# A change to a kernel

A Trainium2 kernel in raw Bass for eight cores. Each change is traced through the code before it is run; then its result is given, and at the end why.

## The inputs

From the reference program:

~~~python
kernel_name = 'mk_seq_preln_d1_jaxref_1024_f5beac'
def setup_inputs(seed: int = 0):
    np.random.seed(seed)
    _w = jnp.asarray
    def _L0_attn_setup():
        import jax, jax.numpy as jnp
        import numpy as np
        HEADS = 16
        key = jax.random.key(seed)
        k0, k1, k2, k3 = jax.random.split(key, 4)
        B, S, E, D = (4, 2048, 1024, 64)
        return {'x': jax.random.normal(k0, (B, S, E), dtype=jnp.float32), 'Wq': jax.random.normal(k1, (E, D), dtype=jnp.float32) * E ** (-0.5), 'Wk': jax.random.normal(k2, (E, D), dtype=jnp.float32) * E ** (-0.5), 'Wv': jax.random.normal(k3, (E, D), dtype=jnp.float32) * E ** (-0.5)}
    _L0_attn_in = _L0_attn_setup()
    def _L0_ffn_setup():
        import jax, jax.numpy as jnp
        import numpy as np
        DIM = 1024
        def _reference_tuple_inner(x, W_r, W_k, W_v, mu_r, mu_k):
            B, T, C = x.shape
            x_prev = jnp.concatenate([jnp.zeros((B, 1, C), x.dtype), x[:, :-1, :]], axis=1)
            xr = mu_r * x + (1.0 - mu_r) * x_prev
            xk = mu_k * x + (1.0 - mu_k) * x_prev
            r = jax.nn.sigmoid(jnp.einsum('btc,dc->btd', xr, W_r))
            k = jnp.einsum('btc,dc->btd', xk, W_k)
            k_act = jnp.square(jax.nn.relu(k))
            out = r * jnp.einsum('btc,dc->btd', k_act, W_v)
            new_state = x[:, -1, :]
            return (out, new_state)
        key = jax.random.key(seed)
        ks = jax.random.split(key, 6)
        B, T, C = (8, 2048, DIM)
        x = jax.random.normal(ks[0], (B, T, C), dtype=jnp.float32)
        s = 1.0 / np.sqrt(C)
        W_r = jax.random.uniform(ks[1], (C, C), jnp.float32, -s, s)
        W_k = jax.random.uniform(ks[2], (C, C), jnp.float32, -s, s)
        W_v = jax.random.uniform(ks[3], (C, C), jnp.float32, -s, s)
        mu_r = jax.random.uniform(ks[4], (C,), jnp.float32)
        mu_k = jax.random.uniform(ks[5], (C,), jnp.float32)
        return {'x': x, 'W_r': W_r, 'W_k': W_k, 'W_v': W_v, 'mu_r': mu_r, 'mu_k': mu_k}
    _L0_ffn_in = _L0_ffn_setup()
    _d = {
        "L0_attn_x": _L0_attn_in["x"],
        "L0_attn_Wq": _L0_attn_in["Wq"],
        "L0_attn_Wk": _L0_attn_in["Wk"],
        "L0_attn_Wv": _L0_attn_in["Wv"],
        "L0_ffn_W_r": _L0_ffn_in["W_r"],
        "L0_ffn_W_k": _L0_ffn_in["W_k"],
        "L0_ffn_W_v": _L0_ffn_in["W_v"],
        "L0_ffn_mu_r": _L0_ffn_in["mu_r"],
        "L0_ffn_mu_k": _L0_ffn_in["mu_k"],
    }
    _x0 = _d["L0_attn_x"]
    _d["L0_attn_x"] = jax.random.normal(jax.random.fold_in(jax.random.key(seed), 1), (4, 4096, 1024), dtype=_x0.dtype)
    del _x0
    return _d
~~~

## The kernel

This version passes the check below. Parts that the changes do not touch are left out, as marked.

~~~python
import numpy as np
from contextlib import ExitStack
import concourse.bass as bass
import concourse.mybir as mybir
from concourse.bass_utils import run_bass_kernel_spmd
F32 = mybir.dt.float32
BF16 = mybir.dt.bfloat16
AF = mybir.ActivationFunctionType
ALU = mybir.AluOpType
AX = mybir.AxisListType
S = 4096
C = 1024
D = 64
CT = 8
KT = 32
TT = 32
TOWN = 16
EPS = 1e-5
RC = 1.0 / C
# ... lines 20 to 27 stand in the diff
    for kt in range(4):
        for n in range(4):
            groups[n].append((kt, 512 * n, 512))
    for kt in range(4, 8):
        groups[1].append((kt, 0, 1024))
    for kt in range(8, 12):
        groups[2].append((kt, 0, 1024))
    for kt in range(4, 12):
        groups[3].append((kt, 1024, 1024))
    for kt in range(12, 16):
        for i0 in (0, 1024):
            groups[3].append((kt, i0, 1024))
    for kt in range(16, 20):
        for i0 in (0, 1024):
            groups[4].append((kt, i0, 1024))
    for kt in range(16):
        groups[5].append((kt, 2048, 1024))
    for kt in range(16):
        groups[7].append((kt, 3072, 1024))
    for kt in range(16, 20):
        for i0 in (2048, 3072):
            groups[7].append((kt, i0, 1024))
    for kt in range(20, 32):
# ... lines 51 to 53 left out
def build_program():
    nc = bass.Bass("TRN2", target_bir_lowering=False)
    x_in = nc.dram_tensor("x_in", [S, C], F32, kind="ExternalInput").ap()
    wqk_in = nc.dram_tensor("wqk_in", [128, 8 * 128], F32, kind="ExternalInput").ap()
    wv_in = nc.dram_tensor("wv_in", [128, 8 * D], F32, kind="ExternalInput").ap()
    wr_in = nc.dram_tensor("wr_in", [128, 8 * C], F32, kind="ExternalInput").ap()
    wk_in = nc.dram_tensor("wk_in", [128, 8 * C], F32, kind="ExternalInput").ap()
    wv2_in = nc.dram_tensor("wv2_in", [128, 8 * C], F32, kind="ExternalInput").ap()
# ... lines 62 to 64 left out
    idsw_in = nc.dram_tensor("idsw_in", [128, 256], F32, kind="ExternalInput").ap()
# ... lines 66 to 68 left out
    NU = len(units)
# ... lines 70 to 72 left out
    last_unit = {}
    halo_unit = {}
    ps_after = []
    cnt = 0
    for n, g in enumerate(groups):
        for u in g:
# ... lines 79 to 81 left out
            k_ = pieces.get(u[0], 0)
            ell_col.append(8 * u[0] + k_)
            pieces[u[0]] = k_ + 1
            last_unit[u[0]] = e_
            if u[1] == 3072:
                halo_unit[u[0]] = e_
            cnt += 2 if u[2] == 1024 else 1
# ... lines 89 to 99 stand in the diff
        onesf = e(nc.sbuf_tensor("onesf", [128, 128], F32))
        mhalf = e(nc.sbuf_tensor("mhalf", [128, 2], F32))
        dumb = e(nc.sbuf_tensor("dumb", [128, 4], F32))
        bnst = e(nc.sbuf_tensor("bnst", [128, 4, 12], F32))
        ag = e(nc.sbuf_tensor("ag", [128, TT, 2], F32))
        nmean = e(nc.sbuf_tensor("nmean", [128, TT], F32))
        vpe = e(nc.sbuf_tensor("vpe", [128, TT], F32))
# ... lines 107 to 117 stand in the diff
        negm = e(nc.sbuf_tensor("negm", [128, KT], F32))
        ellp = e(nc.sbuf_tensor("ellp", [128, KT * 8], F32))
        ell = e(nc.sbuf_tensor("ell", [128, KT], F32))
        rell = e(nc.sbuf_tensor("rell", [128, KT], F32))
        hx = e(nc.sbuf_tensor("hx", [128, 16], F32))
        hs = e(nc.sbuf_tensor("hs", [128, 8], F32))
        hz = e(nc.sbuf_tensor("hz", [128, 8], F32))
        junkL = e(nc.sbuf_tensor("junkL", [128, 3, 1024 + KT], BF16))
        vs = e(nc.sbuf_tensor("vs", [128, KT * D], BF16))
# ... lines 127 to 131 left out
        wqk_cm = [nc.sbuf_tensor("wqk", [128, 8, 128], BF16),
                  nc.sbuf_tensor("wv", [128, 8, D], BF16)]
        wqk, wv = opens(wqk_cm)
        closes(wqk_cm)
        xf_cm = [nc.sbuf_tensor("xf", [128, TOWN, D], F32)]
        xf, = [e(cm) for cm in xf_cm]
# ... lines 138 to 140 left out
        x1_cm = [nc.sbuf_tensor("x1", [128, TOWN, C], F32)]
        x1, = [e(cm) for cm in x1_cm]
# ... lines 143 to 147 left out
        r1b_cm = [nc.sbuf_tensor("wr", [128, 8, C], BF16),
                  nc.sbuf_tensor("wk", [128, 8, C], BF16),
                  nc.sbuf_tensor("wv2", [128, 8, C], BF16),
                  nc.sbuf_tensor("z1T", [128, 8, 1040], BF16)]
        wr, wk, wv2, z1T = [e(cm) for cm in r1b_cm]
# ... lines 153 to 155 left out
        r1c_cm = [nc.sbuf_tensor("xr", [128, 8, 512], BF16),
                  nc.sbuf_tensor("z1", [128, 2, C], BF16),
                  nc.sbuf_tensor("z1k", [128, C], BF16),
                  nc.sbuf_tensor("fill1", [128, 448], F32)]
        xr, z1, z1k, _f1 = [e(cm) for cm in r1c_cm]
        r2a_cm = [nc.sbuf_tensor("qk1", [128, S], BF16),
# ... lines 162 to 165 left out
                  nc.sbuf_tensor("v_sb", [128, 4, 2, 4, D], BF16)]
        qk1, qk2, Prot, junk, vT, v_sb = opens(r2a_cm)
        closes(r2a_cm)
        r2b_cm = [nc.sbuf_tensor("dxk", [128, 2, 8, 512], BF16),
                  nc.sbuf_tensor("rr", [128, 4, C], BF16),
                  nc.sbuf_tensor("ka", [128, 8, 512], BF16),
                  nc.sbuf_tensor("tmp", [128, C], F32),
# ... lines 173 to 180 stand in the diff
        closes(tx_cm)
        F.append(e(nc.psum_tensor("F2", [128, 1024], F32)))
        tb_cm = [nc.psum_tensor(f"tb{i}", [128, 8, 128], BF16) for i in range(2)]
        tb = opens(tb_cm)
        closes(tb_cm)
# ... lines 186 to 192 stand in the diff
        D_WV = sem("D_WV")
        D_C = sem("D_C")
        D_X = [sem(f"D_X{s}") for s in range(8)]
        D_ZT = [sem(f"D_ZT{s}") for s in range(8)]
        D_R = [sem(f"D_R{t}") for t in range(TOWN)]
        D_WR = sem("D_WR")
        D_WK = sem("D_WK")
        D_WV2 = sem("D_WV2")
        D_T2 = [sem(f"D_T2{i}") for i in range(2)]
# ... lines 202 to 217 left out
        P_MX = sem("P_MX")
        V_MX = sem("V_MX")
        P_S = sem("P_S")
# ... lines 221 to 238 stand in the diff
        V_XR = sem("V_XR")
        V_XK = sem("V_XK")
        P_R = sem("P_R")
# ... lines 242 to 248 left out
        P_H = sem("P_H")
        V_H = sem("V_H")
        G_H = sem("G_H")
        block = e(nc.Block())
        def own_p(kt):
            return P0[:, kt, :] if kt < 16 else Prot[:, kt % 4, :]
        zt_n = lambda i: 16 * ((i - NPT) // 8 + 1)
# ... lines 256 to 266 stand in the diff
            def load_x(i):
                if i >= 8:
                    sy.wait_ge(G_Z, i - 7)
                sy.dma_start(out=xst[:, i % 8, :],
                             in_=x_in[i * 128:(i + 1) * 128, :]).then_inc(D_X[i % 8], 16)
            def turn_z(i):
                sc = i // 8
                sy.wait_ge(G_Z, i + 1)
                if i % 8 == 0:
                    sy.wait_ge(P_QK, 2 * (sc - 2) + 2)
                    sy.wait_ge(P_V, 2 * (sc - 2) + 2)
                sy.dma_start_transpose(
# ... lines 279 to 285 left out
            load_x(25)
            for i in range(18, 24):
# ... lines 288 to 303 stand in the diff
                        s = x1_n(q + 1, j) - 1
                        t_ = LN2SEQ[s] if s < 16 else 3
                        c0 = 16 + 128 * (t_ % 8)
                        if s < 16:
# ... lines 308 to 314 stand in the diff
                            ).then_inc(D_T2[s % 2], 16)
                for j in range(4):
                    t_ = 4 * FBLK[q] + j
                    for h in range(2 if 4 * q + j == 15 else 1):
                        cs = slice(512 * h, 512 * h + 512) if 4 * q + j == 15 else slice(0, C)
                        sy.wait_ge(V_Y, 4 * q + j + 1 + h)
                        sy.dma_start(out=y_out[t_ * 128:(t_ + 1) * 128, cs],
                                     in_=x1[:, t_, cs]).then_inc(D_Y, 16)
            sy.wait_ge(D_Y, 16 * (TOWN + 1))
        @block.gpsimd
        def _(g):
            g.dma_start(out=idsw[:, :], in_=idsw_in).then_inc(D_ID, 16)
# ... lines 327 to 330 left out
            def scale(a, w, n):
                g.wait_ge(V_ST, 3 * (a + w))
                g.tensor_scalar(nmean[:, a:a + w], ag[:, a:a + w, 0], -1.0, None,
                                ALU.mult).then_inc(G_ST, 1)
                g.tensor_scalar(vpe[:, a:a + w], ag[:, a:a + w, 1], EPS, None,
                                ALU.add).then_inc(G_ST, 1)
                g.wait_ge(G_ST, 3 * n + 2)
                g.tensor_tensor(rstd[:, a:a + w], vpe[:, a:a + w],
                                bass.AP(mhalf, 0, [[2, 128], [0, w]]),
                                ALU.pow).then_inc(G_ST, 1)
                g.wait_ge(G_ST, 3 * n + 3)
            def apply(i):
                if NPT <= i - 8:
                    g.wait_ge(D_ZT[i % 8], zt_n(i - 8))
                elif i >= 8:
                    g.wait_ge(P_T, i - 7)
                g.tensor_scalar(zst[:, i % 8, :], xst[:, i % 8, :],
                                nmean[:, i:i + 1], rstd[:, i:i + 1],
                                ALU.add, ALU.mult).then_inc(G_Z, 1)
# ... lines 350 to 356 left out
            g.wait_ge(G_Z, TT)
            for i in range(TT - 8, TT):
# ... lines 359 to 368 stand in the diff
                g.tensor_tensor(fold[:, 0:512], x1[:, t_, 0:512], x1[:, t_, 512:1024],
                                ALU.add).then_inc(G_XF, 1)
                g.wait_ge(G_XF, n + 1)
                g.tensor_tensor(fold[:, 512:768], fold[:, 0:256], fold[:, 256:512],
                                ALU.add).then_inc(G_XF, 1)
                g.wait_ge(G_XF, n + 2)
                g.tensor_tensor(fold[:, 768:896], fold[:, 512:640], fold[:, 640:768],
                                ALU.add).then_inc(G_XF, 1)
# ... lines 377 to 391 stand in the diff
        @block.vector
        def _(v):
# ... lines 394 to 399 left out
            def stats_b(i):
                v.bn_stats(bnst[:, i % 4, 6:12], xst[:, i % 8, 512:1024]).then_inc(V_ST, 1)
                v.wait_ge(V_ST, 3 * i + 2)
                v.bn_aggr(ag[:, i, :], bnst[:, i % 4, :]).then_inc(V_ST, 1)
# ... lines 404 to 406 left out
            def t_evac(i):
                v.wait_ge(P_T, i + 1)
                v.tensor_copy(zT[:, i // 8, :, (i % 8) * 128:(i % 8 + 1) * 128],
                              tx[i % 2][:, :, :]).then_inc(V_T, 1)
            def qk_evac(n):
                v.wait_ge(P_QK, n + 1)
                v.tensor_copy(qk1[:, n * 512:(n + 1) * 512], tf[0][:, :]).then_inc(V_QK, 1)
            def sw_evac(n):
                v.wait_ge(P_SW, n + 1)
                v.tensor_copy(qk2[:, n * 512:(n + 1) * 512], tf[1][:, :]).then_inc(V_SW, 1)
            def v_evac(sc):
                v.wait_ge(P_V, 2 * sc + 2)
                v.tensor_copy(vT[:, sc % 2, :], tf[1][:, :]).then_inc(V_V, 1)
            def vt_evac(sc):
                v.wait_ge(P_VT, sc + 1)
                v.tensor_copy(v_sb[:, sc, :, :, :],
                              tb[1][:, 0:4, :].rearrange("p m (h d) -> p h m d", d=D)
                              ).then_inc(V_VT, 1)
            def mx(n):
                v.wait_ge(P_MX, n + 1)
                v.reduce_max(negm[:, 4 * n:4 * n + 4],
                             tf[0][:, :].rearrange("p (a b) -> p a b", b=128),
# ... lines 429 to 499 left out
            for kt in range(KT):
                v.wait_ge(A_EXP, last_unit[kt] + 1)
                v.reduce_sum(ell[:, kt:kt + 1], ellp[:, 8 * kt:8 * kt + pieces[kt]],
                             axis=AX.X).then_inc(V_VS, 1)
                v.wait_ge(V_VS, 3 * kt + 1)
                v.reciprocal(rell[:, kt:kt + 1], ell[:, kt:kt + 1]).then_inc(V_VS, 1)
# ... lines 506 to 513 stand in the diff
                v.wait_ge(G_XF, 4 * t_ + 4)
                v.tensor_tensor(
                    x1[:, t_, :], x1[:, t_, :],
                    bass.AP(out_tok, t_ * D, [[TOWN * D, 128], [0, 16], [1, D]]),
# ... lines 518 to 560 stand in the diff
            def mix_d(c0, w, o, q, n_d):
                v.tensor_tensor(dxk[:, q % 2, :, o:o + w], z1T[:, :, c0:c0 + w],
                                z1T[:, :, c0 - 1:c0 + w - 1], ALU.subtract).then_inc(V_D, 1)
                v.wait_ge(V_D, n_d)
            def mix_r(c0, w, o, q):
                for ct in range(CT):
# ... lines 567 to 573 stand in the diff
                for ct in range(CT):
# ... lines 575 to 599 stand in the diff
                    v.wait_ge(P_H, 3)
                    v.wait_ge(V_H, 3)
                    v.reduce_sum(hs[:, 0:2],
                                 tf[1][:, 0:16].rearrange("p (a b) -> p a b", b=8),
                                 axis=AX.X).then_inc(V_H, 1)
                    v.wait_ge(V_H, 4)
                    v.tensor_scalar(hs[:, 5:7], hs[:, 0:2], RC, None,
                                    ALU.mult).then_inc(V_H, 1)
                    v.wait_ge(V_H, 5)
                    v.tensor_tensor(hs[:, 2:3], hs[:, 5:6], hs[:, 5:6],
                                    ALU.mult).then_inc(V_H, 1)
                    v.wait_ge(V_H, 6)
# ... lines 612 to 617 stand in the diff
                    ln2_x1(6)
                    ln2_x1(7)
                    ln2_x1(8)
                    ln2_stats(2)
                    ln2_shift(2)
                if q == 1:
                    for s in range(9, 13):
                        ln2_x1(s)
                if q == 2:
                    for s in range(13, 16):
                        ln2_x1(s)
                    v.wait_ge(G_H, 1)
                    v.tensor_scalar(hz[:, :], hx[:, 0:8], hs[:, 5:6], hs[:, 4:5],
                                    ALU.subtract, ALU.mult).then_inc(V_H, 1)
                    v.wait_ge(V_H, 8)
                    v.tensor_scalar(z1T[:, :, 15], hz[:, :], hmask[:, 0:1], None,
                                    ALU.mult).then_inc(V_H, 1)
                    v.wait_ge(V_H, 9)
                if q < 3:
# ... lines 637 to 639 left out
                        v.wait_ge(P_K, 4 * q)
                    for h in range(2):
# ... lines 642 to 648 stand in the diff
                    t_ = 4 * FBLK[q] + j
                    v.wait_ge(P_F, 4 * q + j + 1)
# ... lines 651 to 653 left out
                    if 4 * q + j < 15:
                        v.tensor_tensor(tmp[:, :], F[(8 + j) % 3][:, :], rr[:, j, :],
                                        ALU.mult).then_inc(V_TMP, 1)
                        v.wait_ge(V_TMP, 4 * q + j + 1)
                        v.tensor_tensor(x1[:, t_, :], x1[:, t_, :], tmp[:, :],
                                        ALU.add).then_inc(V_Y, 1)
                    else:
                        for h in range(2):
                            cs = slice(512 * h, 512 * h + 512)
                            v.wait_ge(P_F, 16 + h)
                            v.tensor_tensor(tmp[:, cs], F[(8 + j) % 3][:, cs], rr[:, j, cs],
                                            ALU.mult).then_inc(V_TMP, 1)
# ... lines 666 to 680 stand in the diff
            swap = idsw[:, 128:256]
            def T(i):
# ... lines 683 to 685 left out
                elif i >= 2:
                    t.wait_ge(A_T, i - 1)
                for ct in range(CT):
                    ins = t.transpose(tx[i % 2][:, ct, :],
                                      zst[:, i % 8, ct * 128:(ct + 1) * 128], ident)
                ins.then_inc(P_T, 1)
            def QK(n):
# ... lines 693 to 696 left out
                elif n < 4:
# ... lines 698 to 703 left out
                for ct in range(CT):
                    ins = t.matmul(tf[0][:, :], wqk[:, ct, :],
                                   zT[:, (n // 2) % 2, ct, (n % 2) * 512:(n % 2 + 1) * 512],
                                   start=(ct == 0), stop=(ct == CT - 1),
                                   skip_group_check=True)
                ins.then_inc(P_QK, 1)
            def SW(n):
# ... lines 711 to 713 left out
                elif n:
                    t.wait_ge(V_VT, n // 2)
                t.matmul(tf[1][:, :], swap, qk1[:, n * 512:(n + 1) * 512],
                         start=True, stop=True, skip_group_check=True).then_inc(P_SW, 1)
            def MX(n):
# ... lines 719 to 723 left out
                for a in range(4):
                    kt = 4 * n + a
                    ins = t.matmul(tf[0][:, a * 128:(a + 1) * 128],
                                   kk[h, kt * 128:(kt + 1) * 128], qq[h, 0:512:4],
                                   start=True, stop=True, skip_group_check=True,
                                   tile_position=(64 if n else 0, 0))
                ins.then_inc(P_MX, 1)
            def VP(sc):
# ... lines 732 to 734 left out
                for ct in range(CT):
                    for h in range(2):
                        ins = t.matmul(tf[1][64 * h:64 * h + 64, :], wv[:, ct, :],
                                       zT[:, sc % 2, ct, h * 512:(h + 1) * 512],
                                       start=(ct == 0), stop=(ct == CT - 1),
                                       skip_group_check=True, tile_position=(0, 64 * h))
                        if ct == CT - 1:
                            ins.then_inc(P_V, 1)
            def VT(sc):
                t.wait_ge(V_V, sc + 1)
                for m in range(4):
                    ins = t.transpose(tb[1][:, m, :],
                                      vT[:, sc % 2, m * 128:(m + 1) * 128], ident)
                ins.then_inc(P_VT, 1)
            def fill(u_):
                kt, i0, w = units[u_]
                if u_ in g_first:
                    t.wait_ge(V_SW, g_first[u_] + 1)
                if u_ == NF2:
                    t.wait_ge(V_T, NPT - NA)
                if f_prev[u_] >= 0:
                    t.wait_ge(A_EXP, f_prev[u_] + 1)
                f = F[f_of[u_]]
                t.matmul(f[:, 0:512], qk2[0:64, kt * 128:(kt + 1) * 128],
                         qk1[0:64, i0:i0 + 512], start=True, stop=True,
                         skip_group_check=True, tile_position=(0, 0)).then_inc(P_S, 1)
                if w == 1024:
                    t.matmul(f[:, 512:1024], qk1[64:128, kt * 128:(kt + 1) * 128],
                             qk2[64:128, i0 + 512:i0 + 1024], start=True, stop=True,
# ... lines 764 to 776 stand in the diff
                for _ in range(n):
                    fill(begun)
                    begun += 1
# ... lines 780 to 849 left out
            MX(7)
            scores(1)
# ... lines 852 to 900 stand in the diff
                                       wr[:, ct, hh * 512:(hh + 1) * 512],
                                       start=(ct == 0), stop=(ct == CT - 1),
# ... lines 903 to 911 stand in the diff
                    t.wait_ge(A_RL, 4 * q + 1)
# ... lines 913 to 918 stand in the diff
                                       start=(ct == 0), stop=(ct == CT - 1),
                                       skip_group_check=True)
                ins.then_inc(P_K, 1)
            def V(q, j):
                if j == 0:
                    t.wait_ge(A_RL, 4 * q + 3)
                    t.wait_ge(A_KA, 4 * q + 4)
                    if q == 0:
                        t.wait_ge(D_WV2, 16)
# ... lines 928 to 934 left out
                for i in range(16):
                    dt, hh = (i % 8, i // 8) if last else (i // 2, i % 2)
                    ins = t.matmul(F[(8 + j) % 3][:, hh * 512:(hh + 1) * 512],
                                   ka[:, dt, j * 128:(j + 1) * 128],
                                   wv2[:, dt, hh * 512:(hh + 1) * 512],
                                   start=(dt == 0), stop=(dt == CT - 1),
# ... lines 941 to 948 stand in the diff
            for q in range(4):
                if q >= 1:
                    R(q, 0)
                    R(q, 1)
                    R(q, 2)
                for k_ in range(4):
# ... lines 955 to 972 stand in the diff
                if q == 0:
                    t.wait_ge(V_C, 2)
                    t.wait_ge(V_H, 3)
                    t.matmul(tf[1][:, 0:16], onesf[:, :], hx[:, :], start=True, stop=True,
                             skip_group_check=True).then_inc(P_H, 1)
        @block.scalar
        def _(sc):
            sc.wait_ge(V_C, 3)
            sc.activation(dumb[:, 1:2], dumb[:, 0:1], AF.Exp)
            def t_evac(i):
                sc.wait_ge(P_T, i + 1)
                sc.activation(zT[:, i // 8, :, (i % 8) * 128:(i % 8 + 1) * 128],
                              tx[i % 2][:, :, :], AF.Copy).then_inc(A_T, 1)
            def exps(u_):
                kt, i0, w = units[u_]
# ... lines 988 to 994 stand in the diff
                    dst = junk[:, u_ % 3, :]
                else:
                    dst = junkL[:, u_ % 3, 31 - kt:31 - kt + 1024]
                sc.wait_ge(P_S, ps_after[u_])
                sc.activation(dst, F[f_of[u_]][:, 0:w], AF.Exp, bias=negm[:, kt:kt + 1],
                              accum_out=ellp[:, ell_col[u_]:ell_col[u_] + 1]
                              ).then_inc(A_EXP, 1)
            for i in range(NA):
# ... lines 1003 to 1039 stand in the diff
                    sc.wait_ge(V_TMP, 4 * (q - 1) + j + 1)
                f = F[j % 3] if j < 3 else F[1]
                sc.activation(rr[:, j, :], f[:, :], AF.Sigmoid).then_inc(A_SIG, 1)
            def relu_sq(q, k_):
                sc.wait_ge(P_K, 4 * q + k_ + 1)
                sc.activation(rl[:, k_ % 2, :], F[k_ % 3][:, :], AF.Relu).then_inc(A_RL, 1)
                if q >= 1 and k_ == 0:
                    sc.wait_ge(P_F, 4 * q)
# ... lines 1048 to 1065 stand in the diff
            for q in range(4):
                if q >= 1:
                    sig(q, 0)
# ... lines 1069 to 1071 left out
                if nx:
                    ln2_apply(nx[0])
                relu_sq(q, 0)
                if nx:
                    ln2_apply(nx[1])
                relu_sq(q, 1)
                if nx:
                    ln2_apply(nx[2])
                relu_sq(q, 2)
                if nx and nx[3] < 16:
                    ln2_apply(nx[3])
# ... lines 1083 to 1085 left out
def kernel(L0_attn_x, L0_attn_Wq, L0_attn_Wk, L0_attn_Wv,
# ... lines 1087 to 1101 left out
    wr, wk, wv2 = rows(Wr.T), rows(Wkf.T), rows(Wvf.T)
    mu_sb = np.ascontiguousarray(
        np.concatenate([mur.reshape(8, 128).T, muk.reshape(8, 128).T], axis=1))
    ident = np.eye(128, dtype=np.float32)
# ... lines 1106 to 1130 left out
~~~

## The check

Each version is built for the chip and then run in the instruction-level simulator with its race detector on. The run must end, and the outputs must be finite and agree with the reference within bounds. A version can fail by a data race, a semaphore race, a deadlock, NaN or inf, wrong values, a read of memory that it has not written, or a refusal by the build. The simulator fills memory that was never written with NaN and refuses most reads of bytes that still belong to an earlier tile.

## Change 1, to the kernel above

~~~diff
--- before.py
+++ after.py
@@ -20,8 +20,10 @@
 NPT = 16
 NA = 8
 NF2 = 20
+NB = 64
 FBLK = [1, 2, 3, 0]
 LN2SEQ = [3] + list(range(4, 16)) + [0, 1, 2]
+LN2OUT = [3, 4, 5, 6, 7, 0, 1, 2] + list(range(8, 16))
 _PROGRAM_CACHE = {}
 def unit_order():
     groups = [[], [], [], [], [], [], [], []]
@@ -89,11 +91,22 @@
             ps_after.append(cnt)
     f_of = [u % 2 if u < NF2 else (u - NF2 + 2) % 3 for u in range(NU)]
     f_prev = [max([p for p in range(u) if f_of[p] == f_of[u]], default=-1) for u in range(NU)]
+    out_after = {}
+    out_pos = {}
+    for u in range(NB, NU):
+        ready = [k for k in range(KT) if k not in out_pos and last_unit[k] + 4 <= u]
+        if ready and (u - NB) % 2 == 0:
+            kt = min([k for k in ready if k >= 16], default=ready[0])
+            out_after[u] = kt
+            out_pos[kt] = len(out_pos)
+    for kt in range(KT):
+        if kt not in out_pos:
+            out_pos[kt] = len(out_pos)
+    out_seq = sorted(out_pos, key=out_pos.get)
     ctx = ExitStack()
     e = ctx.enter_context
     with ctx:
         idsw = e(nc.sbuf_tensor("idsw", [128, 256], BF16))
-        identf = e(nc.sbuf_tensor("identf", [128, 128], F32))
         mu = e(nc.sbuf_tensor("mu", [128, 16], F32))
         hmask = e(nc.sbuf_tensor("hmask", [128, 1], F32))
         xh = e(nc.sbuf_tensor("xh", [128, 8], F32))
@@ -107,11 +120,7 @@
         rstd = e(nc.sbuf_tensor("rstd", [128, TT], F32))
         so = e(nc.sbuf_tensor("so", [128, TOWN], F32))
         sp = e(nc.sbuf_tensor("sp", [128, TOWN], F32))
-        mo = e(nc.sbuf_tensor("mo", [128, TOWN], F32))
-        mean2 = e(nc.sbuf_tensor("mean2", [128, TOWN], F32))
         nmean2 = e(nc.sbuf_tensor("nmean2", [128, TOWN], F32))
-        sm2 = e(nc.sbuf_tensor("sm2", [128, TOWN], F32))
-        var2 = e(nc.sbuf_tensor("var2", [128, TOWN], F32))
         vpe2 = e(nc.sbuf_tensor("vpe2", [128, TOWN], F32))
         rstd2 = e(nc.sbuf_tensor("rstd2", [128, TOWN], F32))
         nmr2 = e(nc.sbuf_tensor("nmr2", [128, TOWN], F32))
@@ -173,8 +182,8 @@
                   nc.sbuf_tensor("out_tok", [128, TOWN, D], F32),
                   nc.sbuf_tensor("rl", [128, 2, 1024], BF16)]
         dxk, rr, ka, tmp, out_tok, rl = [e(cm) for cm in r2b_cm]
-        outT = tmp
         w8 = tmp[:, 0:512].rearrange("p (a d) -> p a d", d=D)
+        od8 = tmp[:, 512:1024].rearrange("p (a d) -> p a d", d=D)
         F = [e(nc.psum_tensor(f"F{i}", [128, 1024], F32)) for i in range(2)]
         tx_cm = [nc.psum_tensor(f"tx{i}", [128, 8, 128], BF16) for i in range(2)]
         tx = opens(tx_cm)
@@ -186,7 +195,7 @@
         tf_cm = [nc.psum_tensor(f"tf{i}", [128, 512], F32) for i in range(2)]
         tf = opens(tf_cm)
         closes(tf_cm)
-        acc = e(nc.psum_tensor("acc", [128, 1024], F32))
+        acc = e(nc.psum_tensor("acc", [128, TOWN, D], F32))
         sem = lambda name: e(nc.semaphore(name))
         D_ID = sem("D_ID")
         D_WQK = sem("D_WQK")
@@ -221,18 +230,17 @@
         A_EXP = sem("A_EXP")
         V_VS = sem("V_VS")
         P_O = sem("P_O")
-        A_OT = sem("A_OT")
-        V_OT = sem("V_OT")
-        P_OTT = sem("P_OTT")
         A_TOK = sem("A_TOK")
         G_XF = sem("G_XF")
         V_X1 = sem("V_X1")
+        G_X1 = sem("G_X1")
         V_ST2 = sem("V_ST2")
         R_ST2 = sem("R_ST2")
         V_NM = sem("V_NM")
         A_SD = sem("A_SD")
         A_Z1 = sem("A_Z1")
         P_T2 = sem("P_T2")
+        V_T2 = sem("V_T2")
         A_T2 = sem("A_T2")
         G_C0 = sem("G_C0")
         V_D = sem("V_D")
@@ -256,11 +264,14 @@
         def vkt(kt):
             return v_sb[:, kt // 8, (kt // 4) % 2, kt % 4, :]
         c_blk = lambda q: 16 + 512 * (FBLK[q] % 2)
-        xr_n = lambda q, j: min(j + 1, 3) if q == 0 else 2 * q + 2 + j // 2
+        xr_n = lambda q, j: 8 + j if q == 0 else 2 * q + 10 + j // 2
+        xk_n = lambda q: 8 + q
         LN2GRP = [(3, 8), (8, 16), (0, 3)]
         ln2_grp = lambda t_: 0 if 3 <= t_ < 8 else 1 if t_ >= 8 else 2
         x1_n = lambda q, j: 2 + 4 * q + j
-        NP2 = 5
+        NP2 = 3
+        GX1 = {1: 1, 3: 2, 4: 3}
+        vx1_n = lambda s: s + 1 - sum(p < s for p in GX1)
         t2_n = lambda s: 16 * ((s - NP2) // 2 + 1)
         @block.sync
         def _(sy):
@@ -288,16 +299,20 @@
                 turn_z(i)
             for i in range(26, TT):
                 load_x(i)
-            sy.dma_start(out=identf[:, :], in_=idsw_in[:, 0:128]).then_inc(D_C, 16)
             sy.dma_start(out=mu[:, :], in_=mu_in).then_inc(D_C, 16)
             sy.dma_start(out=hmask[:, :], in_=hmask_in).then_inc(D_C, 16)
             sy.dma_start(out=xh[:, :], in_=xh_in).then_inc(D_C, 16)
             for i in range(24, TT):
                 turn_z(i)
             for t_ in range(TOWN):
-                sy.wait_ge(P_O, 4 * (t_ + 1))
+                sy.wait_ge(P_O, out_pos[t_] + 1)
                 sy.dma_start(out=x1[:, t_, :],
                              in_=x_in[t_ * 128:(t_ + 1) * 128, :]).then_inc(D_R[t_], 16)
+            for s in range(NP2, 5):
+                c0 = 16 + 128 * (LN2SEQ[s] % 8)
+                sy.wait_ge(A_Z1, s + 1)
+                sy.dma_start_transpose(out=z1T[:, :, c0:c0 + 128],
+                                       in_=z1[:, s % 2, :]).then_inc(D_T2[s % 2], 16)
             for q in range(4):
                 if q < 3:
                     for j in range(4):
@@ -308,7 +323,8 @@
                             sy.wait_ge(A_Z1, s + 1)
                         else:
                             sy.wait_ge(D_T2[s % 2], t2_n(s - 2))
-                        sy.wait_ge(V_XK, q)
+                        if q >= 1:
+                            sy.wait_ge(V_XK, xk_n(q - 1))
                         sy.dma_start_transpose(
                             out=z1T[:, :, c0:c0 + 128],
                             in_=z1[:, s % 2, :] if s < 16 else z1k[:, :]
@@ -359,10 +375,6 @@
                 g.wait_ge(D_ZT[i % 8], zt_n(i))
             g.dma_start(out=wr[:, :, :].rearrange("p a b -> p (a b)"),
                         in_=wr_in).then_inc(D_WR, 16)
-            g.dma_start(out=wk[:, :, :].rearrange("p a b -> p (a b)"),
-                        in_=wk_in).then_inc(D_WK, 16)
-            g.dma_start(out=wv2[:, :, :].rearrange("p a b -> p (a b)"),
-                        in_=wv2_in).then_inc(D_WV2, 16)
             for t_ in range(TOWN):
                 g.wait_ge(D_R[t_], 16)
                 n = 4 * t_
@@ -377,15 +389,29 @@
                 g.wait_ge(G_XF, n + 3)
                 g.tensor_tensor(xf[:, t_, :], fold[:, 768:832], fold[:, 832:896],
                                 ALU.add).then_inc(G_XF, 1)
+                if t_ == 4:
+                    g.dma_start(out=wk[:, :, :].rearrange("p a b -> p (a b)"),
+                                in_=wk_in).then_inc(D_WK, 16)
+                if t_ == 8:
+                    g.dma_start(out=wv2[:, :, :].rearrange("p a b -> p (a b)"),
+                                in_=wv2_in).then_inc(D_WV2, 16)
+            g.wait_ge(A_TOK, 1)
+            for s in GX1:
+                t_ = LN2SEQ[s]
+                g.wait_ge(G_XF, 4 * t_ + 4)
+                g.tensor_tensor(
+                    x1[:, t_, :], x1[:, t_, :],
+                    bass.AP(out_tok, t_ * D, [[TOWN * D, 128], [0, 16], [1, D]]),
+                    ALU.add).then_inc(G_X1, 1)
             for i in (1, 2):
                 a, b = LN2GRP[i]
-                g.wait_ge(V_ST2, 11 * i + 11)
+                g.wait_ge(V_ST2, 7 * i + 6)
                 g.wait_ge(R_ST2, i)
                 g.tensor_tensor(rstd2[:, a:b], vpe2[:, a:b],
                                 bass.AP(mhalf, 0, [[2, 128], [0, b - a]]),
                                 ALU.pow).then_inc(R_ST2, 1)
-            g.wait_ge(A_T2, 5)
-            g.wait_ge(V_XK, 1)
+            g.wait_ge(D_T2[0], t2_n(4))
+            g.wait_ge(V_XK, xk_n(0))
             g.tensor_copy(z1T[:, :, 15:16], z1T[:, :, 1039:1040]).then_inc(G_C0, 1)
             g.wait_ge(V_H, 7)
             g.tensor_tensor(hs[:, 4:5], hs[:, 3:4], mhalf[:, 0:1], ALU.pow).then_inc(G_H, 1)
@@ -506,8 +532,6 @@
                 v.wait_ge(V_VS, 3 * kt + 2)
                 v.tensor_scalar(vs[:, kt * D:(kt + 1) * D], vkt(kt),
                                 rell[:, kt:kt + 1], None, ALU.mult).then_inc(V_VS, 1)
-            v.wait_ge(P_O, 4 * KT)
-            v.tensor_copy(outT[:, 512:1024], acc[:, 512:1024]).then_inc(V_OT, 1)
             def ln2_x1(s):
                 t_ = LN2SEQ[s]
                 v.wait_ge(D_R[t_], 16)
@@ -518,43 +542,33 @@
                     ALU.add).then_inc(V_X1, 1)
             def ln2_stats(i):
                 a, b = LN2GRP[i]
-                n = 11 * i
+                n = 7 * i
                 o = out_tok[:, a:b, :]
                 w = w8[:, 0:b - a, :]
+                od = od8[:, 0:b - a, :]
                 v.reduce_sum(so[:, a:b], o, axis=AX.X).then_inc(V_ST2, 1)
                 if i:
                     v.wait_ge(V_ST2, n)
-                v.scalar_tensor_tensor(w, o, 8.0, xf[:, a:b, :],
+                v.scalar_tensor_tensor(w, xf[:, a:b, :], 0.125, o,
                                        ALU.mult, ALU.add).then_inc(V_ST2, 1)
                 v.wait_ge(V_ST2, n + 1)
-                v.tensor_scalar(mo[:, a:b], so[:, a:b], 1.0 / D, None,
-                                ALU.mult).then_inc(V_ST2, 1)
-                v.wait_ge(V_ST2, n + 2)
-                v.tensor_tensor(w, w, o, ALU.mult).then_inc(V_ST2, 1)
+                v.scalar_tensor_tensor(od, bass.AP(so, a, [[TOWN, 128], [1, b - a], [0, D]]),
+                                       -1.0 / D, o, ALU.mult, ALU.add).then_inc(V_ST2, 1)
                 v.wait_ge(V_ST2, n + 3)
-                v.tensor_tensor(mean2[:, a:b], mo[:, a:b], ag[:, a:b, 0],
-                                ALU.add).then_inc(V_ST2, 1)
+                v.tensor_tensor(w, w, od, ALU.mult).then_inc(V_ST2, 1)
                 v.wait_ge(V_ST2, n + 4)
                 v.reduce_sum(sp[:, a:b], w, axis=AX.X).then_inc(V_ST2, 1)
                 v.wait_ge(V_ST2, n + 5)
-                v.tensor_tensor(sm2[:, a:b], mean2[:, a:b], ag[:, a:b, 0],
-                                ALU.add).then_inc(V_ST2, 1)
-                v.wait_ge(V_ST2, n + 6)
-                v.scalar_tensor_tensor(var2[:, a:b], sp[:, a:b], 2.0 * RC, ag[:, a:b, 1],
+                v.scalar_tensor_tensor(vpe2[:, a:b], sp[:, a:b], 1.0 / D, vpe[:, a:b],
                                        ALU.mult, ALU.add).then_inc(V_ST2, 1)
-                v.wait_ge(V_ST2, n + 7)
-                v.tensor_tensor(sm2[:, a:b], sm2[:, a:b], mo[:, a:b],
-                                ALU.mult).then_inc(V_ST2, 1)
-                v.tensor_scalar(nmean2[:, a:b], mean2[:, a:b], -1.0, None,
-                                ALU.mult).then_inc(V_ST2, 1)
-                v.wait_ge(V_ST2, n + 9)
-                v.scalar_tensor_tensor(vpe2[:, a:b], var2[:, a:b], EPS, sm2[:, a:b],
-                                       ALU.add, ALU.subtract).then_inc(V_ST2, 1)
+                v.scalar_tensor_tensor(nmean2[:, a:b], so[:, a:b], -1.0 / D, ag[:, a:b, 0],
+                                       ALU.mult, ALU.subtract).then_inc(V_ST2, 1)
             def ln2_shift(i):
                 a, b = LN2GRP[i]
                 if i == 0:
                     v.wait_ge(A_SD, 1)
                     v.reciprocal(rstd2[:, a:b], vpe2[:, a:b]).then_inc(R_ST2, 1)
+                v.wait_ge(V_ST2, 7 * i + 7)
                 v.wait_ge(R_ST2, i + 1)
                 v.tensor_tensor(nmr2[:, a:b], nmean2[:, a:b], rstd2[:, a:b],
                                 ALU.mult).then_inc(V_NM, 1)
@@ -567,7 +581,8 @@
                     ins = v.scalar_tensor_tensor(
                         xr[:, ct, o:o + w], dxk[:, q % 2, ct, o:o + w], mu[:, ct:ct + 1],
                         z1T[:, ct, c0 - 1:c0 + w - 1], ALU.mult, ALU.add)
-                ins.then_inc(V_XR, 1)
+                    if ct == CT - 1 or q == 0 and o == 0:
+                        ins.then_inc(V_XR, 1)
             def mix_k(q):
                 c0 = c_blk(q)
                 v.wait_ge(V_XR, xr_n(q, 3))
@@ -575,25 +590,34 @@
                     ins = v.scalar_tensor_tensor(
                         dxk[:, q % 2, ct, :], dxk[:, q % 2, ct, :], mu[:, 8 + ct:9 + ct],
                         z1T[:, ct, c0 - 1:c0 + 511], ALU.mult, ALU.add)
-                ins.then_inc(V_XK, 1)
+                    if ct == CT - 1 or q == 0:
+                        ins.then_inc(V_XK, 1)
             v.wait_ge(A_TOK, 1)
-            ln2_x1(0)
-            v.wait_ge(A_TOK, 2)
-            v.wait_ge(G_XF, 4 * TOWN)
+            v.wait_ge(G_XF, 4 * 8)
             ln2_stats(0)
             ln2_shift(0)
-            for s in range(1, 5):
-                ln2_x1(s)
-            v.wait_ge(D_C, 64)
-            v.wait_ge(A_T2, 2)
+            v.wait_ge(P_H, 2)
+            v.tensor_copy(hs[:, 7:8], F[0][:, 0:1]).then_inc(V_H, 1)
+            ln2_x1(0)
+            ln2_x1(2)
+            v.wait_ge(P_T2, 1)
+            v.tensor_copy(z1T[:, :, c_blk(0):c_blk(0) + 128], tx[1][:, :, :]).then_inc(V_T2, 1)
+            v.wait_ge(P_T2, 2)
+            v.tensor_copy(z1T[:, :, c_blk(0) - 1:c_blk(0)],
+                          tx[0][:, :, 127:128]).then_inc(V_T2, 1)
+            v.wait_ge(D_C, 48)
+            v.wait_ge(V_T2, 2)
             mix_d(c_blk(0), 128, 0, 0, 1)
             mix_r(c_blk(0), 128, 0, 0)
-            v.wait_ge(A_T2, 3)
+            v.wait_ge(A_T2, 1)
             mix_d(c_blk(0) + 128, 128, 128, 0, 2)
             mix_r(c_blk(0) + 128, 128, 128, 0)
-            v.wait_ge(A_T2, 5)
-            mix_d(c_blk(0) + 256, 256, 256, 0, 3)
-            mix_r(c_blk(0) + 256, 256, 256, 0)
+            v.wait_ge(D_T2[1], t2_n(3))
+            mix_d(c_blk(0) + 256, 128, 256, 0, 3)
+            mix_r(c_blk(0) + 256, 128, 256, 0)
+            v.wait_ge(D_T2[0], t2_n(4))
+            mix_d(c_blk(0) + 384, 128, 384, 0, 4)
+            mix_r(c_blk(0) + 384, 128, 384, 0)
             for q in range(4):
                 mix_k(q)
                 if q == 1:
@@ -612,6 +636,14 @@
                     v.scalar_tensor_tensor(hs[:, 3:4], hs[:, 6:7], EPS, hs[:, 2:3],
                                            ALU.add, ALU.subtract).then_inc(V_H, 1)
                 if q == 0:
+                    v.wait_ge(V_H, 1)
+                    v.tensor_scalar(hx[:, 0:8], xh[:, :], hs[:, 7:8], None,
+                                    ALU.add).then_inc(V_H, 1)
+                    v.wait_ge(V_H, 2)
+                    v.tensor_tensor(hx[:, 8:16], hx[:, 0:8], hx[:, 0:8],
+                                    ALU.mult).then_inc(V_H, 1)
+                    v.wait_ge(A_TOK, 3)
+                    v.wait_ge(G_XF, 4 * TOWN)
                     ln2_stats(1)
                     ln2_x1(5)
                     ln2_shift(1)
@@ -642,7 +674,7 @@
                         c0 = c_blk(q + 1) + 256 * h
                         for s in (x1_n(q + 1, 2 * h) - 1, x1_n(q + 1, 2 * h + 1) - 1):
                             v.wait_ge(D_T2[s % 2], t2_n(s))
-                        mix_d(c0, 256, 256 * h, q + 1, 4 + 2 * q + h)
+                        mix_d(c0, 256, 256 * h, q + 1, 5 + 2 * q + h)
                         v.wait_ge(P_R, 4 * q + 2 * h + 2)
                         mix_r(c0, 256, 256 * h, q + 1)
                 for j in range(4):
@@ -666,15 +698,6 @@
                             v.wait_ge(V_TMP, 16 + h)
                             v.tensor_tensor(x1[:, t_, cs], x1[:, t_, cs], tmp[:, cs],
                                             ALU.add).then_inc(V_Y, 1)
-                    if q == 0 and j == 0:
-                        v.wait_ge(P_H, 2)
-                        v.tensor_copy(hs[:, 7:8], tf[0][:, 0:1]).then_inc(V_H, 1)
-                        v.wait_ge(V_H, 1)
-                        v.tensor_scalar(hx[:, 0:8], xh[:, :], hs[:, 7:8], None,
-                                        ALU.add).then_inc(V_H, 1)
-                        v.wait_ge(V_H, 2)
-                        v.tensor_tensor(hx[:, 8:16], hx[:, 0:8], hx[:, 0:8],
-                                        ALU.mult).then_inc(V_H, 1)
         @block.tensor
         def _(t):
             ident = idsw[:, 0:128]
@@ -764,13 +787,13 @@
                              skip_group_check=True, tile_position=(64, 0)).then_inc(P_S, 1)
             def out_mm(kt):
                 t.wait_ge(V_VS, 3 * kt + 3)
-                for w in (0, 2, 1, 3):
-                    half = w // 2
-                    t.matmul(acc[64 * half:64 * half + 64, (w % 2) * 512:(w % 2 + 1) * 512],
-                             vs[:, kt * D:(kt + 1) * D],
-                             own_p(kt)[:, w * 512:(w + 1) * 512],
-                             start=(kt == 0), stop=(kt == KT - 1), skip_group_check=True,
-                             tile_position=(0, 64 * half)).then_inc(P_O, 1)
+                for i, t_ in enumerate(LN2OUT):
+                    ins = t.matmul(acc[:, t_, :], own_p(kt)[:, t_ * 128:(t_ + 1) * 128],
+                                   vs[:, kt * D:(kt + 1) * D],
+                                   start=(kt == out_seq[0] and i % 8 == 0), stop=(kt == KT - 1),
+                                   skip_group_check=True)
+                    if i == 15 or kt == KT - 1 and i == 7:
+                        ins.then_inc(P_O, 1)
             begun = 0
             def scores(n):
                 nonlocal begun
@@ -852,49 +875,47 @@
             VP(3)
             scores(2)
             VT(3)
-            nxt = begun
-            done = 0
+            assert begun == NB
             t.wait_ge(V_MX, 8)
             t.wait_ge(V_VT, 4)
-            while nxt < NU:
-                fill(nxt)
-                if done < KT and last_unit[done] + 4 <= nxt:
-                    out_mm(done)
-                    done += 1
-                nxt += 1
-            for kt in range(done, KT):
+            for u_ in range(NB, NU):
+                fill(u_)
+                if u_ in out_after:
+                    out_mm(out_after[u_])
+            for kt in out_seq[len(out_after):]:
                 out_mm(kt)
             t.wait_ge(A_EXP, NU)
-            t.wait_ge(D_C, 64)
-            for j in range(8):
-                if j == 0:
-                    t.wait_ge(A_OT, 1)
-                if j == 4:
-                    t.wait_ge(V_OT, 1)
-                ins = t.transpose(F[0][:, j * 128:(j + 1) * 128],
-                                  outT[:, j * 128:(j + 1) * 128], identf[:, :])
-                if j % 4 == 3:
-                    ins.then_inc(P_OTT, 1)
-            def T2(s):
-                if s >= 2:
-                    t.wait_ge(A_T2, s - 1)
-                t.wait_ge(A_Z1, s + 1)
+            for kt in range(KT):
+                for h in range(2):
+                    ins = t.matmul(F[0][64 * h:64 * h + 64, 0:1],
+                                   vs[:, kt * D:(kt + 1) * D],
+                                   junkL[:, halo_unit[kt] % 3, 1054 - kt:1055 - kt],
+                                   start=(kt == 0), stop=(kt == KT - 1),
+                                   skip_group_check=True,
+                                   tile_position=(0, 64 * h))
+                    if kt == KT - 1:
+                        ins.then_inc(P_H, 1)
+            def T2(s, n, to):
+                t.wait_ge(A_Z1, n)
                 for ct in range(CT):
                     src = (z1k[:, ct * 128:(ct + 1) * 128] if s == 0
                            else z1[:, s % 2, ct * 128:(ct + 1) * 128])
-                    ins = t.transpose(tb[s % 2][:, ct, :], src, ident)
+                    ins = t.transpose(to[:, ct, :], src, ident)
                 ins.then_inc(P_T2, 1)
             def R(q, j):
-                t.wait_ge(V_XR, xr_n(q, j))
                 if q == 0 and j == 0:
                     t.wait_ge(D_WR, 16)
-                    t.wait_ge(A_TOK, 2)
+                    t.wait_ge(V_H, 1)
+                else:
+                    t.wait_ge(V_XR, xr_n(q, j))
                 if j < 3 and q >= 1:
                     t.wait_ge(V_TMP, 4 * (q - 1) + j + 2)
                 if j == 3:
                     t.wait_ge(A_RL, 4 * q + 2)
                 f = F[j % 3] if j < 3 else F[1]
                 for ct in range(CT):
+                    if q == 0 and j == 0:
+                        t.wait_ge(V_XR, ct + 1)
                     for hh in range(2):
                         ins = t.matmul(f[:, hh * 512:(hh + 1) * 512],
                                        xr[:, ct, j * 128:(j + 1) * 128],
@@ -903,9 +924,10 @@
                                        skip_group_check=True)
                 ins.then_inc(P_R, 1)
             def K(q, k_):
-                t.wait_ge(V_XK, q + 1)
                 if q == 0 and k_ == 0:
                     t.wait_ge(D_WK, 16)
+                else:
+                    t.wait_ge(V_XK, xk_n(q) if q else 8)
                 if k_ < 3:
                     t.wait_ge(A_SIG, 4 * q + k_ + 1)
                 else:
@@ -913,6 +935,8 @@
                 for dd in range(2):
                     dt = 2 * k_ + dd
                     for ct in range(CT):
+                        if q == 0 and k_ == 0 and dd == 0:
+                            t.wait_ge(V_XK, ct + 1)
                         ins = t.matmul(F[k_ % 3][:, dd * 512:(dd + 1) * 512],
                                        wk[:, ct, dt * 128:(dt + 1) * 128],
                                        dxk[:, q % 2, ct, :],
@@ -941,8 +965,10 @@
                                    skip_group_check=True)
                     if i == 15 or last and i == 7:
                         ins.then_inc(P_F, 1)
-            for s in range(NP2):
-                T2(s)
+            T2(1, 1, tx[1])
+            T2(0, 2, tx[0])
+            t.wait_ge(A_TOK, 3)
+            T2(2, 3, tb[0])
             R(0, 0)
             R(0, 1)
             R(0, 2)
@@ -955,18 +981,6 @@
                     K(q, k_)
                 R(q, 3)
                 V(q, 0)
-                if q == 0:
-                    t.wait_ge(A_T2, NP2)
-                    for kt in range(KT):
-                        for h in range(2):
-                            ins = t.matmul(tf[0][64 * h:64 * h + 64, 0:1],
-                                           vs[:, kt * D:(kt + 1) * D],
-                                           junkL[:, halo_unit[kt] % 3, 1054 - kt:1055 - kt],
-                                           start=(kt == 0), stop=(kt == KT - 1),
-                                           skip_group_check=True,
-                                           tile_position=(0, 64 * h))
-                            if kt == KT - 1:
-                                ins.then_inc(P_H, 1)
                 V(q, 1)
                 V(q, 2)
                 V(q, 3)
@@ -988,7 +1002,7 @@
                 if u_ in g_first:
                     sc.wait_ge(V_MX, g_first[u_] + 1)
                 if i0 == 0 and kt >= 20:
-                    sc.wait_ge(P_O, 4 * (kt - 3))
+                    sc.wait_ge(P_O, out_pos[kt - 4] + 1)
                 if i0 < 2048:
                     dst = own_p(kt)[:, i0:i0 + w]
                 elif i0 == 2048:
@@ -1003,37 +1017,29 @@
                 t_evac(i)
             for u_ in range(NU):
                 exps(u_)
-            sc.wait_ge(P_O, 4 * KT)
-            sc.activation(outT[:, 0:512], acc[:, 0:512], AF.Copy).then_inc(A_OT, 1)
             sc.activation(dumb[:, 2:3], dumb[:, 0:1], AF.Sqrt)
-            for h in range(2):
-                sc.wait_ge(P_OTT, h + 1)
-                sc.activation(
-                    out_tok[:, :, :].rearrange("p (h j) d -> p h j d",
-                                               h=2)[:, :, 4 * h:4 * h + 4, :],
-                    F[0][:, 512 * h:512 * h + 512].rearrange("p (j h d) -> p h j d", h=2, d=D),
-                    AF.Copy).then_inc(A_TOK, 1)
+            sc.wait_ge(P_O, KT)
+            sc.activation(out_tok[:, 3:8, :], acc[:, 3:8, :], AF.Copy).then_inc(A_TOK, 1)
+            sc.activation(out_tok[:, 0:3, :], acc[:, 0:3, :], AF.Copy).then_inc(A_TOK, 1)
+            sc.wait_ge(P_O, KT + 1)
+            sc.activation(out_tok[:, 8:16, :], acc[:, 8:16, :], AF.Copy).then_inc(A_TOK, 1)
             def ln2_apply(s):
                 t_ = LN2SEQ[s]
-                sc.wait_ge(V_X1, s + 1)
+                if s in GX1:
+                    sc.wait_ge(G_X1, GX1[s])
+                else:
+                    sc.wait_ge(V_X1, vx1_n(s))
                 sc.wait_ge(V_NM, ln2_grp(t_) + 1)
-                if 3 <= s < NP2 + 2:
-                    sc.wait_ge(P_T2, s - 1)
-                elif s >= NP2 + 2:
+                if s == 3:
+                    sc.wait_ge(P_T2, 1)
+                elif s == 4:
+                    sc.wait_ge(P_T2, 3)
+                elif s > 4:
                     sc.wait_ge(D_T2[s % 2], t2_n(s - 2))
                 sc.activation(z1k[:, :] if s == 0 else z1[:, s % 2, :], x1[:, t_, :],
                               AF.Identity,
                               bias=nmr2[:, t_:t_ + 1],
                               scale=rstd2[:, t_:t_ + 1]).then_inc(A_Z1, 1)
-            def t2_evac(s):
-                c0 = 16 + 128 * (LN2SEQ[s] % 8)
-                sc.wait_ge(P_T2, s + 1)
-                if s == 0:
-                    sc.activation(z1T[:, :, 527:528], tb[0][:, :, 127:128],
-                                  AF.Copy).then_inc(A_T2, 1)
-                else:
-                    sc.activation(z1T[:, :, c0:c0 + 128], tb[s % 2][:, :, :],
-                                  AF.Copy).then_inc(A_T2, 1)
             def sig(q, j):
                 sc.wait_ge(P_R, 4 * q + j + 1)
                 if q >= 1:
@@ -1048,18 +1054,16 @@
                 sc.wait_ge(A_RL, 4 * q + k_ + 1)
                 sc.activation(ka[:, 2 * k_:2 * k_ + 2, :].rearrange("p a b -> p (a b)"),
                               rl[:, k_ % 2, :], AF.Square).then_inc(A_KA, 1)
-            sc.wait_ge(V_ST2, 11)
+            sc.wait_ge(V_ST2, 6)
             sc.activation(vpe2[:, 3:8], vpe2[:, 3:8], AF.Sqrt).then_inc(A_SD, 1)
+            ln2_apply(1)
             ln2_apply(0)
-            ln2_apply(1)
-            t2_evac(0)
             ln2_apply(2)
-            t2_evac(1)
             ln2_apply(3)
-            t2_evac(2)
+            sc.wait_ge(P_T2, 3)
+            sc.activation(z1T[:, :, c_blk(0) + 128:c_blk(0) + 256], tb[0][:, :, :],
+                          AF.Copy).then_inc(A_T2, 1)
             ln2_apply(4)
-            t2_evac(3)
-            t2_evac(4)
             sig(0, 0)
             sig(0, 1)
             sig(0, 2)
~~~

### Trace

1. The diff in order.
 - Constants: `NB`, `LN2OUT`, and an `out_after`/`out_pos`/`out_seq` order for `out_mm`.
 - SBUF: `identf`, `mo`, `mean2`, `sm2`, `var2`, `outT` go; `od8` is the second half of `tmp`.
 - PSUM: `acc` becomes `[128, TOWN, D]`.
 - Semaphores: `A_OT`, `V_OT`, `P_OTT` go; `G_X1`, `V_T2` arrive; `xr_n`, `xk_n`, `NP2`, `vx1_n` are renumbered.
 - Sync: `D_C` loses one DMA, the x1 reloads wait on `out_pos`, and s = 3, 4 become DMA transposes.
 - Pool: `wk`/`wv2` loads move, and three x1 adds are new.
 - Vector: new statistics, halo, copies from `tx`, and per-ct increments.
 - PE: token-major `out_mm`, halo into `F[0]`, T2 into `tx`/`tb[0]`.
 - ACT: out_tok straight from `acc`, reordered applies.

2. The order of `out_mm`. The printed groups give 4, 8, 8, 20, 8, 16 units, so 64 precede the 3072 units. kt 0..15 then end at 64..79 and kt 16..19 at 81, 83, 85, 87. With four units for each kt from 20 (that loop body is left out), the ends are 91..135 and NU is 136. The sequence is u=68→0, 70→1, …, 84→8, 86→16, 88→17, 90→18, 92→19, 94→9, 96→20, 98→10, 100→21, …, 118→15, 120→26, 124→27, 128→28, 132→29. kt 30 and 31 stay for the tail. The order starts with 0 and ends with 31. `assert begun == NB` fits 64; some `scores` calls are left out.

3. Can this order deadlock? `exps` for kt=20 is unit 88 and needs `out_mm(16)`, issued after `fill(86)`. kt=24 is unit 104 and needs `out_mm(20)` after `fill(96)`; kt=31 is unit 132 and needs `out_mm(27)` after `fill(124)`. Each fill waits only for an older exp. `last_unit` rises with kt, so vector's in-order loop, which feeds `V_VS, 3 * kt + 3`, does not hold back a kt chosen early. No cycle appears.

4. Accumulation in `acc`. Tiles 0–7 occupy one 2 KiB bank and 8–15 the next. `start` falls on t=3 and t=8 of kt=0, the first matmul in each bank. The Trainium skill's PSUM page says such a matmul clears the written-bits of the whole bank over the quadrants written, and later groups on disjoint columns then overwrite. All 128 partitions are written, so stale data under tiles 4..7, 0..2 and 9..15 is overwritten. The earlier users of these banks are closed by `V_MX, 8` and `V_VT, 4`.

5. P_O. Each kt gives one increment; kt=31 gives an extra one after i=7. `P_O, KT` = 32 therefore means bank 0 finished (tiles 3–7, 0–2), and 33 both banks. ACT reads bank 0 while PE writes bank 1, so there is no bank clash. The x1 reload waits `out_pos[t_] + 1`, which means that P0 slot has been consumed. out_mm(31) also waited for vector's last `A_EXP`, unit 135, so ACT's out_tok and vector's `tmp` come after every junk write.

6. Operand meaning. lhsT is own_p's 128 query columns and rhs is vs `[128, 64]`, giving token × D, the layout out_tok wants.

7. Statistics. The variance sum is Σ(o + 0.125·xf)(o − mo)/64 + var + eps. 2/1024 equals 0.125/64, and `vpe` already holds var + EPS. `nmean2` is −so/64 − mean. There are seven increments: od waits n+1, the product n+3, sp n+4, vpe2 n+5. ACT uses 6, Pool 13 and 20, the shift 7i+7. `od8` needs at most 8·64 = 512 columns, which fits. Group reuse of `w` waits n; od is rewritten after that, and the values agree.

8. Pool's adds: s = 1, 3, 4 are tiles 4, 6, 7, within out_tok 3:8, covered by `A_TOK, 1`. The reloads and folds are covered by `G_XF`. Vector's sequence 0, 2, 5, 6… gives vx1_n 1, 2, 3, 4, and `G_X1` gives 1, 2, 3. Vector's later `x1 += tmp` on these tiles follows D_T2/P_T2 waits that imply the apply and so the Pool write.

9. T2 buffers. Does `tx`, which shares F2, hold live scores? PE waited `A_EXP, NU`. R(0,2) rewrites F2 after `V_XR` 10, which vector raises after `V_T2, 2`. `tb[0]` lies over acc; `A_TOK, 3` precedes its write. The halo's F[0] is read before `V_H` 1, and R(0,0) waits for that. The later tf[1] matmul comes after A_TOK 3 too.

10. z1 slots. ACT order is 1, 0, 2, 3, 4. T2 takes A_Z1 1, 2, 3. s=3 overwrites z1[1] after P_T2 1; s=4 overwrites z1[0] after P_T2 3. Sync's s=3 and 4 wait A_Z1 4 and 5 and write columns 784 and 912. `t2_n` is 16 for s=3 and 4, 32 for 5 and 6, 112 for 15 and 16. s=5 waits its slot's earlier transpose, so no count mixes two transfers in flight.

11. Column 527, the block-0 halo, is overwritten by s=8's transpose, and sync no longer waits at q=0 (the old wait was for 0). Apply(8) needs `vx1_n(8)` = 6, raised by ln2_x1(8). Vector issues that after mix_k(0), and before it waits `V_ST2` and `R_ST2` for later work. mix_k's last increment is V_XK 8. Vector's queue is strict FIFO by the skill, and a chain through `A_Z1, 9` follows. The overwrite is held.

12. Mix counts. q=0 gives V_XR 8, 9, 10, 11 and V_XK 8. Later quarters give 12, 13, … = `2 * q + 10 + j // 2` and 9, 10, 11. V_D runs 1..4, then 5 + 2q + h. R(0,0) and K(0,0) step `ct + 1`; K's dd=1 follows all eight waits.

13. Start-up chain. ACT raises A_TOK 3, vector runs stats 0, ACT takes the sqrt, V_NM 1 follows, Pool finishes folds and G_X1 1, and apply(1) runs. Vector's `P_H, 2` needs only exps and out_mm. R_ST2 alternates vector, Pool, Pool; Pool's second wait, V_ST2 13, comes after mix_k(0), which needs only s ≤ 4. D_C now has three DMAs = 48, as waited. V_H runs 1, 2, 3 before PE's third P_H. No wait lacks its increment.

14. The forecast is a pass. The riskiest new access is the single `start` per acc bank together with ACT's early bank-0 read, closed by the whole-bank clear and `kt == KT - 1 and i == 7`. What remains uncertain is in left-out lines and column 527.

Verdict before the run: it passes the check (chance of passing: 83 in 100).

### Result

The version passed the check. It also gave the right result on a Trainium2 chip.

## Why change 1 passed

A near version failed with a data race:

~~~text
PsumBankConflict: PSUM bank conflict (core 0): Activation READ(acc) and the earlier PE WRITE(acc) both use PSUM bank 6, partitions 0-31, and nothing orders them: the earlier instruction is PE instruction #1080 and engine Activation is only synchronized with PE instructions through #1069.
Prior Instruction I-2722 :  PE Matmult out=[dt.float32@acc_set+128:[[1024, 128], [1, 64]]] in=[dt.bfloat16@vs_set+1984:[[2048, 128], [1, 64]], dt.bfloat16@Prot_set+6400:[[8192, 128], [1, 128]]] start_tensor_calc=False stop_tensor_calc=True tile_size=(128, 128) tile_position=(0, 0)  update:S[P_O]++1
[cut]
~~~

From that version to this one:

~~~diff
--- before.py
+++ after.py
@@ -24,5 +24,5 @@
 FBLK = [1, 2, 3, 0]
 LN2SEQ = [3] + list(range(4, 16)) + [0, 1, 2]
-LN2OUT = [4, 3, 5, 6, 7] + list(range(8, 16)) + [0, 1, 2]
+LN2OUT = [3, 4, 5, 6, 7, 0, 1, 2] + list(range(8, 16))
 _PROGRAM_CACHE = {}
 def unit_order():
@@ -544,5 +544,5 @@
                 a, b = LN2GRP[i]
                 n = 7 * i
-                o = acc[:, a:b, :] if i == 0 else out_tok[:, a:b, :]
+                o = out_tok[:, a:b, :]
                 w = w8[:, 0:b - a, :]
                 od = od8[:, 0:b - a, :]
@@ -593,5 +593,5 @@
                     if ct == CT - 1 or q == 0:
                         ins.then_inc(V_XK, 1)
-            v.wait_ge(P_O, KT)
+            v.wait_ge(A_TOK, 1)
             v.wait_ge(G_XF, 4 * 8)
             ln2_stats(0)
@@ -599,5 +599,4 @@
             v.wait_ge(P_H, 2)
             v.tensor_copy(hs[:, 7:8], F[0][:, 0:1]).then_inc(V_H, 1)
-            v.wait_ge(A_TOK, 1)
             ln2_x1(0)
             ln2_x1(2)
@@ -792,7 +791,7 @@
                     ins = t.matmul(acc[:, t_, :], own_p(kt)[:, t_ * 128:(t_ + 1) * 128],
                                    vs[:, kt * D:(kt + 1) * D],
-                                   start=(kt == out_seq[0]), stop=(kt == KT - 1),
+                                   start=(kt == out_seq[0] and i % 8 == 0), stop=(kt == KT - 1),
                                    skip_group_check=True)
-                    if i == 15 or kt == KT - 1 and i == 4:
+                    if i == 15 or kt == KT - 1 and i == 7:
                         ins.then_inc(P_O, 1)
             begun = 0
@@ -1022,7 +1021,7 @@
             sc.wait_ge(P_O, KT)
             sc.activation(out_tok[:, 3:8, :], acc[:, 3:8, :], AF.Copy).then_inc(A_TOK, 1)
+            sc.activation(out_tok[:, 0:3, :], acc[:, 0:3, :], AF.Copy).then_inc(A_TOK, 1)
             sc.wait_ge(P_O, KT + 1)
             sc.activation(out_tok[:, 8:16, :], acc[:, 8:16, :], AF.Copy).then_inc(A_TOK, 1)
-            sc.activation(out_tok[:, 0:3, :], acc[:, 0:3, :], AF.Copy).then_inc(A_TOK, 1)
             def ln2_apply(s):
                 t_ = LN2SEQ[s]
~~~

The easiest place to break is ACT's early read of `acc`. Tiles 0 to 7 are 8 × 64 × 4 bytes = one 2 KiB bank, tiles 8 to 15 the next. For kt=31 the passing `LN2OUT` starts `[3, 4, 5, 6, 7, 0, 1, 2]`, and `kt == KT - 1 and i == 7` raises `P_O` to 32 only after all eight. Both bank-6 copies follow `sc.wait_ge(P_O, KT)`; PE's remaining `acc` writes of that loop go only to the other bank, which ACT reads after 33.

The near version raised `P_O` to 32 at i=4 and left tiles 0, 1, 2 for last. ACT then read `acc[:, 3:8, :]` while those writes to the same bank were outstanding. The message fits: `acc_set+128` is tile 2, `vs_set+1984` is kt=31, and #1069 to #1080 is 11, from i=4 to i=15.

The rule comes from the message and the PSUM page: collisions go by bank and quadrant, not by address.

The near version's `start=(kt == out_seq[0])` on every tile would also have cleared earlier tiles' written bits, so by the PSUM page kt=0's term is lost except in each bank's last-started tile. The `i % 8 == 0` term prevents that loss.

The trace in hindsight. Step 5 decided it, with step 4 for the start flag; both name the real risk.

Step 1 is false in "are renumbered" for `xk_n` and `vx1_n`: the diff adds both, and only `xr_n` and `NP2` are changed.

Step 3 is false in "Each fill waits only for an older exp": `fill` also waits `V_SW` for units in `g_first` and `V_T` at unit 20.

Step 11 is false in "before it waits `V_ST2` and `R_ST2`": `ln2_stats(1)` and `ln2_shift(1)` stand before `ln2_x1(8)`; only group 2 follows it. The hold on column 527 survives.

Step 13 is false in "Pool's second wait, V_ST2 13": 13 is its first `V_ST2` wait, 20 its second.

Step 2's unit counts from kt=20 and step 5's memory overlays rest on left-out lines. The pass settles the column 527 doubt in the simulator; the chip run gave the right result.

To carry over. When a semaphore is raised part-way through a matmul sequence so another engine can read early, check that every write of that sequence to that whole PSUM bank comes before the increment, and that, where accumulation groups open at once share a bank and quadrant, only the first matmul issued there has the start flag.
